# A change to a kernel

A Trainium2 kernel in raw Bass. Each change is traced through the code before it is run; then its result is given, and at the end why.

## The inputs

The reference program's inputs, by name, type and shape:

~~~text
x: float32 [8192, 128]
adj: float32 [8192, 8192]
L0_gnn_edge_index: int32 [2, 100]
L0_gnn_L: float32 [2, 2]
L0_gnn_mass: float32 [8192]
L0_gnn_evals0: float32 [64]
L0_gnn_evals1: float32 [128]
L0_gnn_diffusion_time: float32 [2, 128]
L1_gnn_Wq: float32 [128, 128]
L1_gnn_bq: float32 [128]
L1_gnn_Wk: float32 [128, 128]
L1_gnn_bk: float32 [128]
L1_gnn_Wv: float32 [128, 128]
L1_gnn_bv: float32 [128]
L1_gnn_Ws: float32 [128, 128]
L1_gnn_bs: float32 [128]
L1_gnn_Wb: float32 [384, 1]
~~~

## The kernel

This version passes the check below. Parts that the changes do not touch are left out, as marked.

~~~python
from contextlib import ExitStack
import numpy as np
import concourse.bass as bass
from concourse import mybir
F32 = mybir.dt.float32
BF16 = mybir.dt.bfloat16
U32 = mybir.dt.uint32
I32 = mybir.dt.int32
ALU = mybir.AluOpType
ACT = mybir.ActivationFunctionType
AX_X = mybir.AxisListType.X
P = 128
N = 8192
C = 128
T = N // P
V0, V1 = 64, 128
H, HC = 4, 32
BANK = 512
HALF = N // 2
NBUF = 4
EPS = 1e-5
SCALE = float(1.0 / np.sqrt(np.float32(HC)))
FAR = 1e30
CREDIT = 1
SEG = 1024
SEGS = HALF // SEG
NCAND = N // SEG * 8
SLOTS = [k - 1 for k, tiles in ((29, 1), (16, 1), (15, 1), (14, 2), (13, 4), (12, 4), (11, 7), (10, 8), (9, 9), (8, 9),
                            (7, 8), (6, 5), (5, 3), (4, 2)) for _ in range(tiles)]
assert len(SLOTS) == T and SLOTS == sorted(SLOTS, reverse=True)
FEWEST, NCLS = 4, 16
MOST = FEWEST + NCLS - 1
ROW = 260
AT_COL, AT_VAL, AT_ID = C, C + NCAND, C + 2 * NCAND
WIDE0 = [sum(SLOTS[:j]) + j for j in range(T + 1)]
RING = 3
WAYS_SLOTS = {ways: [sum(SLOTS[j % ways:j + 1:ways]) for j in range(T)] for ways in (2, RING)}
def runs(key):
    out = []
    for j in range(T):
        if j and key(j) == key(j - 1):
            out[-1][1] += 1
        else:
            out.append([j, 1])
    return out
def for_tiles(eng, body, ways, step=None, per=None):
    if ways == 2:
        parts = runs(lambda j: (SLOTS[j], SLOTS[min(j + 2, T - 1)], j >= T - 2, j < 4))
    else:
        parts = runs(lambda j: (SLOTS[j], j < 4))
    for first, tiles in parts:
        turns = tiles // ways if tiles >= 2 * ways else 0
        if turns:
            assert first >= 2 * ways
            with eng.Fori(0, turns) as turn:
                if step:
                    step.enter(turn, sum(per(first + k) for k in range(ways)))
                for k in range(ways):
                    body(first + k, turn)
                if step:
                    step.leave(turns)
        for j in range(first + ways * turns, first + tiles):
            body(j, 0)
class Steps:
    def __init__(self, eng, sem, carrier=None):
        self.eng, self.sem, self.base, self.turn, self.k, self.carrier = eng, sem, 0, None, 0, carrier
    def __call__(self, ins, carry=False):
        self.k += 1
        ins.then_inc(self.sem, 1)
        past = self.base if self.turn is None else self.turn * self.per + self.base
        self.eng.wait_ge(self.sem, past + self.k)
        if carry and self.turn is not None:
            self.eng.sem_inc(self.carrier, 1)
    def enter(self, turn, per):
        self.base += self.k
        self.turn, self.per, self.k = turn, per, 0
    def leave(self, turns):
        assert self.k == self.per, (self.k, self.per)
        self.base += turns * self.per
        self.turn, self.k = None, 0
def build_program(nc, x, adj, mass, evals0, evals1, diff_time, Wq, bq, bq_row, Wk, bk, bk_row, Wv, bv, Ws, bs, Wb, out):
    with ExitStack() as ctx:
        def sb(name, shape, dt=F32):
            return ctx.enter_context(nc.sbuf_tensor(name, shape, dt))
        def sem(name):
            return ctx.enter_context(nc.semaphore(name))
        keep = nc.dram_tensor("kept_rows", [N, 2 * C], F32, kind="Internal").ap()
        records = nc.dram_tensor("records", [N, ROW], F32, kind="Internal").ap()
        y_table = nc.dram_tensor("y_table", [N, C], F32, kind="Internal").ap()
        kv_table = nc.dram_tensor("kv_table", [N, 2 * C], F32, kind="Internal").ap()
        xsq_rows = nc.dram_tensor("xsq_rows", [N, 5 * C], F32, kind="Internal").ap()
        REC = T * ROW
# ... lines 93 to 98 left out
        adj0 = N + REC
# ... lines 100 to 102 left out
        free_at = [0]
        def carve(words):
            free_at[0] += words
            return arena[:, free_at[0] - words:free_at[0]]
        KMAX = SLOTS[0]
# ... lines 108 to 110 left out
        free_at[0] = adj0
        y_prod = [carve(SLOTS[b] * C) for b in range(2)]
        assert free_at[0] <= adj0 + N
        free_at[0] = 0
        drawn_kv = [carve((SLOTS[b] + 1) * 2 * C) for b in range(RING)]
        qk_prod = carve((KMAX + 1) * C)
        ev_prod = [carve((SLOTS[b] + 1) * C) for b in range(RING)]
        pre_all = carve(N).rearrange("p (t c) -> p t c", c=C)
        assert free_at[0] >= adj0 + N
        cols_all = carve(WIDE0[T]).bitcast(U32)
        valid_all = carve(WIDE0[T])
        lower_all = carve(WIDE0[T])
        xsqkv = [carve(5 * C) for b in range(2)]
        xsq_in = [carve(3 * C) for b in range(RING)]
        catf = [carve(3 * C) for b in range(RING)]
        out_rows = [carve(C) for b in range(RING)]
        att = carve(C)
        logits = carve((KMAX + 1) * H)
        assert free_at[0] <= 3 * N + REC
        ident = sb("ident", [P, P])
# ... lines 131 to 138 left out
        b_all = sb("b_all", [P, 4 * C])
        bq_col = sb("bq_col", [P, 1])
        bk_col = sb("bk_col", [P, 1])
        Wb_rows = sb("Wb_rows", [P, 3 * C])
        xm = [sb(f"xm{b}", [P, C]) for b in range(NBUF)]
        minus_half = sb("minus_half", [P, 1])
# ... lines 145 to 151 left out
        rstd = sb("rstd", [P, 1])
# ... lines 153 to 157 left out
        cat = sb("cat", [P, 3 * C])
# ... lines 159 to 187 left out
        top = sb("top", [P, 32])
        draw_cols = [sb(f"draw_cols{b}", [P, KMAX], U32) for b in range(2)]
        weight = [sb(f"weight{b}", [P, KMAX]) for b in range(2)]
        stats = sb("stats", [P, 6])
        mom = sb("mom", [P, 2])
        root = sb("root", [P, 1])
        mean_all = sb("mean_all", [P, T])
        var_all = sb("var_all", [P, T])
        eps_col = sb("eps_col", [P, 1])
        draw2_cols = [sb(f"draw2_cols{b}", [P, KMAX], U32) for b in range(RING)]
        draw_id = [sb(f"draw_id{b}", [P, 1], U32) for b in range(RING)]
        diag = sb("diag", [P, T])
        small = sb("small", [P, 24])
        rstd_all = sb("rstd_all", [P, T])
        NHOT = NCLS * T
        hot = junk[1][:, 0:NHOT]
        up = arena[:, adj0:adj0 + NHOT]
        place = arena[:, adj0 + NHOT:adj0 + 2 * NHOT]
        no_rows = sb("no_rows", [P, BANK], BF16)
        bank = [ctx.enter_context(nc.psum_tensor(f"bank{b}", [P, BANK], F32)) for b in range(8)]
# ... lines 208 to 242 left out
        inv_ready = sem("inv_ready")
# ... lines 244 to 249 left out
        N_CONST = 16
        N_READY = 2 * SEGS + 4 + 2 * NCLS
        carried = sem("carried")
# ... lines 253 to 270 left out
        fast_step = sem("fast_step")
# ... lines 272 to 279 left out
        rowT_psum = sem("rowT_psum")
        rowT_ready = sem("rowT_ready")
        lin_ready = sem("lin_ready")
        lin_used = sem("lin_used")
# ... lines 284 to 287 left out
        xsq_back = [sem(f"xsq_back{b}") for b in range(RING)]
        cols_back = [sem(f"cols_back{b}") for b in range(RING)]
        drawn2 = [sem(f"drawn2{b}") for b in range(RING)]
        drawn2_used = sem("drawn2_used")
        xr_copied = sem("xr_copied")
        arg_ready = sem("arg_ready")
        e_ready = sem("e_ready")
        z_ready = sem("z_ready")
        ez_ready = sem("ez_ready")
        blended = sem("blended")
        power_ready = sem("power_ready")
        final_ready = sem("final_ready")
        final_stored = [sem(f"final_stored{b}") for b in range(RING)]
        def dense_sync(sp):
            sp.wait_ge(adj_summed, 2 * T)
            with sp.Fori(0, T) as t:
                for half in range(2):
                    sp.wait_ge(turned_psum[1], (t * 8 + 4 * half - 4 if half else t * 8) + CREDIT)
                    sp.dma_start(adj_buf[half], adj[bass.ds(t * P, P), half * HALF:(half + 1) * HALF])\
                      .then_inc(block_landed[half], 16)
                sp.wait_ge(x1_ready, t + CREDIT)
                sp.dma_start(x_tile[:], x[bass.ds(t * P, P), :]).then_inc(x_landed, 16)
                sp.wait_ge(kept_ready, t + 1 + CREDIT)
                sp.dma_start(keep[bass.ds(t * P, P), :], kept[:]).then_inc(kept_stored, 16)
            sp.wait_ge(kept_stored, 16 * T + CREDIT)
            with sp.Fori(0, T) as t:
# ... lines 314 to 323 left out
        def dense_pool(pool):
            with pool.Fori(0, T) as t:
                pool.wait_ge(var_ready, t + 1)
                pool.tensor_tensor(rstd[:], moments[:, 1:2], minus_half[:], ALU.pow).then_inc(rstd_ready, 1)
            with pool.Fori(0, T) as t:
                pool.wait_ge(var2_ready, t + 1)
                pool.tensor_tensor(rstd[:], moments[:, 1:2], minus_half[:], ALU.pow).then_inc(rstd2_ready, 1)
# ... lines 331 to 351 left out
                def add_group(j):
                    pe.wait_ge(turned_sbuf[j % 2], t * 8 + (j // 2 + 1) + CREDIT)
                    for i in range(4):
                        m = 4 * j + i
                        mm = pe.matmul(bank[2][:, 0:C], turned[j % 2][:, i * P:(i + 1) * P], y_rows[:, m, :],
                                       start=m == 0, stop=m == T - 1)
                    mm.then_inc(turned_used[j % 2], 1)
                    return mm
# ... lines 360 to 389 left out
                    def add_values(j):
                        pe.wait_ge(p_sbuf[j % 2], u * 8 + (j // 2 + 1) + CREDIT)
                        for i in range(4):
                            m = 4 * j + i
                            mm = pe.matmul(bank[2][:, 0:HC], turned[j % 2][:, i * P:(i + 1) * P],
                                           v_rows[:, m, h * HC:(h + 1) * HC], start=m == 0, stop=m == T - 1)
                        mm.then_inc(p_used[j % 2], 1)
                        return mm
# ... lines 398 to 411 left out
            def normalise(src, dst, asked, given, count):
                step(dve.reduce_sum(moments[:, 0:1], src, AX_X))
                step(dve.tensor_scalar(moments[:, 0:1], moments[:, 0:1], 1.0 / C, None, ALU.mult))
                step(dve.tensor_scalar(centred[:], src, moments[:, 0:1], None, ALU.subtract))
                step(dve.scalar_tensor_tensor(out=squares[:], in0=centred[:], scalar=1.0, in1=centred[:],
                                              op0=ALU.mult, op1=ALU.mult, accum_out=moments[:, 1:2]))
                dve.tensor_scalar(moments[:, 1:2], moments[:, 1:2], 1.0 / C, EPS, ALU.mult, ALU.add).then_inc(asked, 1)
                dve.wait_ge(given, count)
                return dve.tensor_scalar(dst, centred[:], rstd[:], None, ALU.mult)
# ... lines 421 to 493 left out
        def at(first, turn, ways=2):
            return first + ways * turn
        def stored(first, turn, ways=2):
            return 16 * (first // ways) + 16 * turn
        def gathered(first, turn, ways):
            return 16 * SLOTS[first] * turn + 16 * WAYS_SLOTS[ways][first]
        def own_and_slots(first, turn, ways):
            return bass.ds(WIDE0[first] + ways * (SLOTS[first] + 1) * turn, SLOTS[first] + 1)
        def slots_of(first, turn, ways):
            return bass.ds(WIDE0[first] + 1 + ways * (SLOTS[first] + 1) * turn, SLOTS[first])
        def carry(eng, carrier, turn):
            if not isinstance(turn, int):
                eng.sem_inc(carrier, 1)
        def sparse_sync(sp):
# ... lines 508 to 512 left out
            def load_cols(first, turn):
                b, t = first % RING, at(first, turn, RING)
                if first >= RING:
                    sp.wait_ge(drawn2_used, t - (RING - 1))
                carry(sp, carried_sp, turn)
                sp.dma_start(draw2_cols[b][:, 0:SLOTS[first]], cols_all[:, slots_of(first, turn, RING)])\
                  .then_inc(cols_back[b], 16)
            def load_rows(first, turn):
                b, t = first % RING, at(first, turn, RING)
                rows = bass.ds(t * P, P)
                sp.dma_start(drawn_kv[b][:, 0:2 * C], xsq_rows[rows, 3 * C:]).then_inc(xsq_back[b], 16)
                if first >= RING:
                    sp.wait_ge(blended, t - (RING - 1))
                carry(sp, carried_sp, turn)
                sp.dma_start(xsq_in[b], xsq_rows[rows, 0:3 * C]).then_inc(xsq_back[b], 16)
            def load(first, turn):
                if first >= RING:
                    load_cols(first, turn)
                load_rows(first, turn)
# ... lines 532 to 539 left out
        def gather(pool, table, cols, s, to, done):
            pool.indirect_dma_start(out=to, out_offset=None, in_=table,
                                    in_offset=bass.IndirectOffsetOnAxis(ap=cols[:, s:s + 1], axis=0)).then_inc(done, 16)
        def scatter(pool, table, ids, of, done):
            pool.indirect_dma_start(out=table, out_offset=bass.IndirectOffsetOnAxis(ap=ids, axis=0), in_=of,
                                    in_offset=None).then_inc(done, 16)
        def sparse_pool(pool):
# ... lines 547 to 551 left out
            def store_kv(first, turn):
                p = first % 2
                pool.wait_ge(lin_used, at(first, turn) + 1)
                carry(pool, carried_pool, turn)
                scatter(pool, kv_table, draw_id[p][:], xsqkv[p][:, 3 * C:], kv_stored[p])
            def draw(first, turn):
                p = first % 2
                pool.wait_ge(draw_ready, at(first, turn) + 1)
                if first >= 2:
                    pool.wait_ge(drawn_used, at(first, turn) - 1)
                carry(pool, carried_pool, turn)
                for s in range(SLOTS[first]):
                    gather(pool, y_table, draw_cols[p], s, drawn_y[p][:, s * C:(s + 1) * C], drawn[p])
                if first >= 2:
                    store_kv(first - 2, turn)
# ... lines 567 to 569 left out
            for p in range(2):
                pool.wait_ge(kv_stored[p], 16 * (T // 2))
            def power(first, turn):
                t = at(first, turn, RING)
                pool.wait_ge(blended, t + 1)
                pool.tensor_tensor(rstd_all[:, bass.ds(t, 1)], var_all[:, bass.ds(t, 1)], minus_half[:], ALU.pow)\
                    .then_inc(power_ready, 1)
            def store_out(first, turn):
                b = first % RING
                pool.wait_ge(final_ready, at(first, turn, RING) + 1)
                carry(pool, carried_pool, turn)
                scatter(pool, out, draw_id[b][:], out_rows[b], final_stored[b])
            def draw2(first, turn):
                b = first % RING
                pool.wait_ge(cols_back[b], stored(first, turn, RING) + 16)
                carry(pool, carried_pool, turn)
                for s in range(SLOTS[first]):
                    gather(pool, kv_table, draw2_cols[b], s, drawn_kv[b][:, (s + 1) * 2 * C:(s + 2) * 2 * C], drawn2[b])
                if first >= 3:
                    power(first - 3, turn)
                if first >= 4:
                    store_out(first - 4, turn)
# ... lines 592 to 596 left out
        def sparse_scalar(act):
            def store_xsq(first, turn):
                p, t = first % 2, at(first, turn)
                act.wait_ge(lin_used, t + 1)
                act.dma_start(xsq_rows[bass.ds(t * P, P), :], xsqkv[p]).then_inc(xsq_stored[p], 16)
            def layer0(first, turn):
                t = at(first, turn)
                act.wait_ge(mean_ready, t + 1)
                act.activation(root[:], mom[:, 1:2], ACT.Sqrt, bias=eps_col[:]).then_inc(root_ready, 1)
                if first >= 1:
                    store_xsq(first - 1, turn)
                act.wait_ge(rowT_psum, t + 1)
                act.activation(x1T[:], bank[4][:, 0:P], ACT.Copy).then_inc(rowT_ready, 1)
            for_tiles(act, layer0, 2)
            store_xsq(T - 1, 0)
            def exp_z(first, turn):
                act.wait_ge(z_ready, at(first, turn, RING) + 1)
                act.activation(small[:, 20:21], small[:, 16:17], ACT.Exp, scale=-1.0).then_inc(ez_ready, 1)
            def layer1(first, turn):
                b, t = first % RING, at(first, turn, RING)
                act.wait_ge(xsq_back[b], 2 * stored(first, turn, RING) + 32)
                act.activation(catf[b][:, C:2 * C], xsq_in[b][:, C:2 * C], ACT.Copy).then_inc(xr_copied, 1)
                act.wait_ge(arg_ready, t + 1)
                e = logits[:, 0:(SLOTS[first] + 1) * H]
                act.activation(e, e, ACT.Exp).then_inc(e_ready, 1)
                if first >= 1:
                    exp_z(first - 1, turn)
            for_tiles(act, layer1, RING)
            exp_z(T - 1, 0)
        def sparse_tensor(pe):
            def layer0(first, turn):
                p, t = first % 2, at(first, turn)
                pe.wait_ge(drawn_used, t + 1)
                for s in range(SLOTS[first]):
                    pe.matmul(bank[p][:, 0:C], ident[:], y_prod[p][:, s * C:(s + 1) * C], start=s == 0, stop=False)
                pe.matmul(bank[p][:, 0:C], ident[:], rec[:, t, 0:C], start=False, stop=True).then_inc(pre_ready, 1)
                pe.wait_ge(row_ready, t + 1)
                pe.transpose(bank[4][:, 0:P], xsqkv[p][:, 0:C], ident[:]).then_inc(rowT_psum, 1)
                pe.wait_ge(rowT_ready, t + 1)
                pe.matmul(bank[6 + p][:], x1T[:], W_all[:], start=True, stop=True).then_inc(lin_ready, 1)
            for_tiles(pe, layer0, 2)
            def layer1(first, turn):
                b = first % RING
                pe.wait_ge(drawn2_used, at(first, turn, RING) + 1)
                for s in range(SLOTS[first] + 1):
                    mm = pe.matmul(bank[b][:, 0:C], ident[:], ev_prod[b][:, s * C:(s + 1) * C], start=s == 0,
                                   stop=s == SLOTS[first])
                mm.then_inc(att_ready, 1)
            for_tiles(pe, layer1, RING)
        def sparse_vector(dve):
            step = Steps(dve, fast_step, carried)
            def wide(ap, n):
                return ap.unsqueeze(2).to_broadcast([P, ap.shape[1], n])
            def over(ap, n):
                return ap.unsqueeze(1).to_broadcast([P, n, ap.shape[1]])
            def fill(first, turn):
                p, t, K = first % 2, at(first, turn), SLOTS[first]
                rounds = -(-K // 8)
                dve.wait_ge(record_back, t * 16 + 16)
                step(dve.scalar_tensor_tensor(out=codes[0][:], in0=rec[:, t, AT_VAL:AT_VAL + NCAND], scalar=0.0,
                                              in1=rec[:, t, AT_COL:AT_COL + NCAND], op0=ALU.is_gt, op1=ALU.mult))
                step(dve.scalar_tensor_tensor(out=codes[0][:], in0=rec[:, t, AT_COL:AT_COL + NCAND],
                                              scalar=rec[:, t, AT_ID + 1:AT_ID + 2], in1=codes[0][:],
                                              op0=ALU.not_equal, op1=ALU.mult), True)
                held = codes[0]
                for r in range(rounds):
                    eight = top[:, 8 * r:8 * r + 8]
                    step(dve.max(eight, held[:]), r + 1 < rounds)
                    if r + 1 < rounds:
                        rest = codes[1 + r % 2]
                        step(dve.match_replace(rest[:], eight, held[:], 0.0), True)
                        held = rest
                same = match[:, 0:K * NCAND].rearrange("p (s c) -> p s c", c=NCAND)
                step(dve.tensor_tensor(same, wide(top[:, 0:K], NCAND), over(codes[0][:], K), ALU.is_equal))
                step(dve.tensor_tensor(same, same, over(rec[:, t, AT_VAL:AT_VAL + NCAND], K), ALU.mult))
                dve.tensor_reduce(weight[p][:, 0:K], same, AX_X, ALU.add)
                at_slots = slots_of(first, turn, 2)
                dve.tensor_scalar(valid_all[:, at_slots], top[:, 0:K], 0.0, None, ALU.is_gt)
                dve.tensor_scalar(lower_all[:, at_slots], top[:, 0:K], 0.0, -FAR, ALU.is_equal, ALU.mult)
                dve.tensor_copy(id_all[:, bass.ds(t, 1)], rec[:, t, AT_ID:AT_ID + 1])
                step(dve.tensor_scalar(draw_cols[p][:, 0:K], top[:, 0:K], 1.0, 0.0, ALU.subtract, ALU.max))
                dve.tensor_copy(cols_all[:, at_slots], draw_cols[p][:, 0:K]).then_inc(draw_ready, 1)
            def weigh_y(first, turn):
                p, t, K = first % 2, at(first, turn), SLOTS[first]
                dve.wait_ge(drawn[p], gathered(first, turn, 2))
                dve.tensor_tensor(y_prod[p][:, 0:K * C].rearrange("p (s c) -> p s c", c=C),
                                  drawn_y[p][:, 0:K * C].rearrange("p (s c) -> p s c", c=C),
                                  wide(weight[p][:, 0:K], C), ALU.mult).then_inc(drawn_used, 1)
            def measure(first, turn):
                dve.wait_ge(pre_ready, at(first, turn) + 1)
                carry(dve, carried, turn)
                step(dve.bn_stats(stats[:], bank[first % 2][:, 0:C]), True)
                dve.bn_aggr(mom[:], stats[:]).then_inc(mean_ready, 1)
            def take_lin(first, turn):
                p, t = first % 2, at(first, turn)
                dve.wait_ge(lin_ready, t + 1)
                if first >= 2:
                    dve.wait_ge(kv_stored[p], stored(first, turn))
                dve.tensor_copy(draw_id[p][:], id_all[:, bass.ds(t, 1)])
                dve.tensor_tensor(xsqkv[p][:, C:], bank[6 + p][:], b_all[:], ALU.add).then_inc(lin_used, 1)
            def normalise_x1(first, turn):
                p, t = first % 2, at(first, turn)
                dve.wait_ge(root_ready, t + 1)
                if first >= 2:
                    dve.wait_ge(xsq_stored[p], stored(first, turn))
                step(dve.reciprocal(rstd[:], root[:]))
                dve.tensor_scalar(xsqkv[p][:, 0:C], bank[p][:, 0:C], mom[:, 0:1], rstd[:], ALU.subtract, ALU.mult)\
                   .then_inc(row_ready, 1)
            def layer0(first, turn):
                weigh_y(first, turn)
                if first + 2 < T:
                    fill(first + 2, turn)
                measure(first, turn)
                if first >= 1:
                    take_lin(first - 1, turn)
                normalise_x1(first, turn)
            for t in range(T):
                dve.scalar_tensor_tensor(out=rec[:, t, 0:C], in0=y_rows[:, t, :], scalar=diag[:, t:t + 1],
                                         in1=rec[:, t, 0:C], op0=ALU.mult, op1=ALU.add).then_inc(own_added, 1)
            dve.wait_ge(y_stored, 16 * 4)
            dve.wait_ge(own_added, T)
            dve.memset(valid_all, 1.0)
            step(dve.memset(lower_all, 0.0))
            fill(0, 0)
            fill(1, 0)
            for_tiles(dve, layer0, 2, step, lambda first: 6 + 2 * -(-SLOTS[first + 2] // 8))
            take_lin(T - 1, 0)
            def score(first, turn):
                b, K = first % RING, SLOTS[first] + 1
                at_slots = own_and_slots(first, turn, RING)
                dve.wait_ge(drawn2[b], gathered(first, turn, RING))
                dve.wait_ge(xsq_back[b], 2 * stored(first, turn, RING) + 32)
                kv = drawn_kv[b][:, 0:K * 2 * C].rearrange("p (s c) -> p s c", c=2 * C)
                qk = qk_prod[:, 0:K * C]
                step(dve.tensor_tensor(qk.rearrange("p (s c) -> p s c", c=C), kv[:, :, 0:C],
                                       over(xsq_in[b][:, 2 * C:], K), ALU.mult))
                lg = logits[:, 0:K * H]
                lg3 = lg.rearrange("p (s h) -> p s h", h=H)
                lgT = lg.rearrange("p (s h) -> p h s", h=H)
                step(dve.tensor_reduce(lg, qk.rearrange("p (x c) -> p x c", c=HC), AX_X, ALU.add))
                step(dve.scalar_tensor_tensor(out=lg3, in0=lg3, scalar=SCALE, in1=wide(lower_all[:, at_slots], H),
                                              op0=ALU.mult, op1=ALU.add))
                step(dve.tensor_reduce(small[:, 0:H], lgT, AX_X, ALU.max))
                dve.tensor_tensor(lg3, lg3, over(small[:, 0:H], K), ALU.subtract).then_inc(arg_ready, 1)
            def weigh_v(first, turn):
                b, t, K = first % RING, at(first, turn, RING), SLOTS[first] + 1
                kv = drawn_kv[b][:, 0:K * 2 * C].rearrange("p (s c) -> p s c", c=2 * C)
                lg3 = logits[:, 0:K * H].rearrange("p (s h) -> p s h", h=H)
                dve.wait_ge(e_ready, t + 1)
                step(dve.tensor_tensor(lg3, lg3, wide(valid_all[:, own_and_slots(first, turn, RING)], H), ALU.mult))
                dve.tensor_tensor(
                    ev_prod[b][:, 0:K * C].rearrange("p (s h c) -> p s h c", h=H, c=HC),
                    kv[:, :, C:].rearrange("p s (h c) -> p s h c", c=HC),
                    lg3.unsqueeze(3).to_broadcast([P, K, H, HC]), ALU.mult).then_inc(drawn2_used, 1)
                step(dve.tensor_reduce(small[:, 4:8], lg3.rearrange("p s h -> p h s"), AX_X, ALU.add))
                step(dve.scalar_tensor_tensor(out=small[:, 8:12], in0=small[:, 4:8], scalar=0.0, in1=small[:, 4:8],
                                              op0=ALU.is_equal, op1=ALU.add))
                dve.reciprocal(small[:, 12:16], small[:, 8:12]).then_inc(inv_ready, 1)
            def gate(first, turn):
                b, t = first % RING, at(first, turn, RING)
                dve.wait_ge(inv_ready, t + 1)
                dve.wait_ge(att_ready, t + 1)
                step(dve.tensor_tensor(catf[b][:, 0:C].rearrange("p (c h) -> p h c", h=H),
                                       bank[b][:, 0:C].rearrange("p (h c) -> p h c", h=H),
                                       wide(small[:, 12:16], HC), ALU.mult))
                dve.wait_ge(xr_copied, t + 1)
                step(dve.tensor_tensor(catf[b][:, 2 * C:], catf[b][:, 0:C], catf[b][:, C:2 * C], ALU.subtract))
                dve.scalar_tensor_tensor(out=cat[:], in0=catf[b], scalar=1.0, in1=Wb_rows[:], op0=ALU.mult,
                                         op1=ALU.mult, accum_out=small[:, 16:17]).then_inc(z_ready, 1)
            def blend(first, turn):
                b, t = first % RING, at(first, turn, RING)
                dve.wait_ge(ez_ready, t + 1)
                step(dve.tensor_scalar(small[:, 21:22], small[:, 20:21], 1.0, None, ALU.add))
                step(dve.reciprocal(small[:, 22:23], small[:, 21:22]))
                step(dve.scalar_tensor_tensor(out=att, in0=catf[b][:, 2 * C:], scalar=small[:, 22:23],
                                              in1=catf[b][:, 0:C], op0=ALU.mult, op1=ALU.subtract))
                step(dve.tensor_tensor(pre_all[:, t, :], xsq_in[b][:, 0:C], att, ALU.subtract), True)
                step(dve.bn_stats(stats[:], pre_all[:, t, :]), True)
                step(dve.bn_aggr(mom[:], stats[:]))
                dve.tensor_copy(mean_all[:, bass.ds(t, 1)], mom[:, 0:1])
                dve.tensor_scalar(var_all[:, bass.ds(t, 1)], mom[:, 1:2], EPS, None, ALU.add).then_inc(blended, 1)
            def finish(first, turn):
                b, t = first % RING, at(first, turn, RING)
                dve.wait_ge(power_ready, t + 1)
                if first >= RING:
                    dve.wait_ge(final_stored[b], stored(first, turn, RING))
                dve.tensor_copy(draw_id[b][:], id_all[:, bass.ds(t, 1)])
                dve.tensor_scalar(out_rows[b], pre_all[:, t, :], mean_all[:, bass.ds(t, 1)],
                                  rstd_all[:, bass.ds(t, 1)], ALU.subtract, ALU.mult).then_inc(final_ready, 1)
            def layer1(first, turn):
                score(first, turn)
                if first >= 1:
                    gate(first - 1, turn)
                weigh_v(first, turn)
                if first >= 1:
                    blend(first - 1, turn)
                if first >= 3:
                    finish(first - 3, turn)
            for_tiles(dve, layer1, RING, step, lambda first: 15)
            gate(T - 1, 0)
            finish(T - 3, 0)
            blend(T - 1, 0)
            finish(T - 2, 0)
            finish(T - 1, 0)
        block = ctx.enter_context(nc.Block())
        @block.sync
# ... lines 803 to 816 left out
            def load_block(h, g, b):
                rows = bass.ds((g * NBUF + b) * P, P)
                sp.dma_start(adj_buf[b], adj[rows, h * HALF:(h + 1) * HALF]).then_inc(adj_landed[b], 16)
# ... lines 820 to 874 left out
            def file(h, g, b):
                t = g * NBUF + b
                pool.wait_ge(cand_ready, g * NBUF + (h * T + b + 1))
                pool.sem_inc(carried_pool, 1)
                at = h * SEGS * 8
                step(pool.tensor_copy(cand_float[:], cand_col[b][:]))
                step(pool.tensor_tensor(rec[:, t, AT_COL + at:AT_COL + at + SEGS * 8], cand_float[:], seg_start[h][:],
                                        ALU.add))
                pool.tensor_copy(rec[:, t, AT_VAL + at:AT_VAL + at + SEGS * 8], cand_val[b][:]).then_inc(cand_used, 1)
# ... lines 884 to 900 left out
            def weigh(g, b):
                t = g * NBUF + b
                act.activation(xm[b][:], rec[:, t, 0:C], ACT.Copy, scale=mass_sb[:, bass.ds(t, 1)])\
                   .then_inc(xm_ready, 1)
            def count(h, g, b):
                t = g * NBUF + b
                act.wait_ge(adj_landed[b], g * 16 + 16 * (h * (T // NBUF) + 1))
                done = g * NBUF + (h * T + b)
                if h or b or not isinstance(g, int):
                    act.wait_ge(counted, done)
                act.activation(junk[0], adj_buf[b], ACT.Sign, accum_out=n_pos[:, h, bass.ds(t, 1)])
                act.activation(junk[1], adj_buf[b], ACT.Relu, scale=-1.0, accum_out=n_neg[:, h, bass.ds(t, 1)])\
                   .then_inc(counted, 1)
# ... lines 914 to 940 left out
            def add_block(h, g, b, first, last):
                pe.wait_ge(adj_landed[b], g * 16 + 16 * (h * (T // NBUF) + 1))
                pe.wait_ge(xm_ready, g * NBUF + (h * T + b + 1))
                for k in range(8):
                    if h and first:
                        pe.wait_ge(y_scaled, k + 1)
                    mm = pe.matmul(bank[k][:], xm[b][:], adj_buf[b][:, k * BANK:(k + 1) * BANK],
                                   start=first, stop=last)
                mm.then_inc(adj_summed, 1)
# ... lines 950 to 984 left out
        def _(dve):
# ... lines 986 to 1034 left out
            NB = NCLS * T // BANK
# ... lines 1036 to 1072 left out
_INS = ["x", "adj", "L0_gnn_mass", "L0_gnn_evals0", "L0_gnn_evals1", "L0_gnn_diffusion_time",
        "L1_gnn_Wq", "L1_gnn_bq", "L1_gnn_bq_row", "L1_gnn_Wk", "L1_gnn_bk", "L1_gnn_bk_row", "L1_gnn_Wv", "L1_gnn_bv",
        "L1_gnn_Ws", "L1_gnn_bs", "L1_gnn_Wb"]
def kernel(**inputs):
# ... lines 1077 to 1083 left out
    for name in _INS:
# ... lines 1085 to 1089 left out
        args.append(nc.dram_tensor(f"in_{name}_dram", a.shape, _mybir.dt.from_np(a.dtype), kind="ExternalInput").ap())
    args.append(nc.dram_tensor("out_dram", (N, C), F32, kind="ExternalOutput").ap())
# ... lines 1092 to 1095 left out
~~~

## The check

Each version is built for the chip and then run in the instruction-level simulator with its race detector on. The run must end, and the outputs must be finite and agree with the reference within bounds. A version can fail by a data race, a semaphore race, a deadlock, NaN or inf, wrong values, a read of memory that it has not written, or a refusal by the build. The simulator fills memory that was never written with NaN and refuses most reads of bytes that still belong to an earlier tile.

## Change 1, to the kernel above

~~~diff
--- before.py
+++ after.py
@@ -71,6 +71,13 @@
         self.eng.wait_ge(self.sem, past + self.k)
         if carry and self.turn is not None:
             self.eng.sem_inc(self.carrier, 1)
+    def mark(self, ins):
+        self.k += 1
+        ins.then_inc(self.sem, 1)
+        return self.k
+    def need(self, place):
+        past = self.base if self.turn is None else self.turn * self.per + self.base
+        self.eng.wait_ge(self.sem, past + place)
     def enter(self, turn, per):
         self.base += self.k
         self.turn, self.per, self.k = turn, per, 0
@@ -115,14 +122,12 @@
         drawn_kv = [carve((SLOTS[b] + 1) * 2 * C) for b in range(RING)]
         qk_prod = carve((KMAX + 1) * C)
         ev_prod = [carve((SLOTS[b] + 1) * C) for b in range(RING)]
-        pre_all = carve(N).rearrange("p (t c) -> p t c", c=C)
-        assert free_at[0] >= adj0 + N
+        free_at[0] = max(free_at[0], adj0 + N)
         cols_all = carve(WIDE0[T]).bitcast(U32)
-        valid_all = carve(WIDE0[T])
         lower_all = carve(WIDE0[T])
         xsqkv = [carve(5 * C) for b in range(2)]
-        xsq_in = [carve(3 * C) for b in range(RING)]
-        catf = [carve(3 * C) for b in range(RING)]
+        rows_in = [carve(4 * C) for b in range(RING)]
+        summed = [carve(C) for b in range(RING)]
         out_rows = [carve(C) for b in range(RING)]
         att = carve(C)
         logits = carve((KMAX + 1) * H)
@@ -191,14 +196,13 @@
         stats = sb("stats", [P, 6])
         mom = sb("mom", [P, 2])
         root = sb("root", [P, 1])
-        mean_all = sb("mean_all", [P, T])
-        var_all = sb("var_all", [P, T])
+        mean_var = [sb(f"mean_var{b}", [P, 2]) for b in range(RING)]
+        inv_root = [sb(f"inv_root{b}", [P, 1]) for b in range(RING)]
         eps_col = sb("eps_col", [P, 1])
         draw2_cols = [sb(f"draw2_cols{b}", [P, KMAX], U32) for b in range(RING)]
         draw_id = [sb(f"draw_id{b}", [P, 1], U32) for b in range(RING)]
         diag = sb("diag", [P, T])
         small = sb("small", [P, 24])
-        rstd_all = sb("rstd_all", [P, T])
         NHOT = NCLS * T
         hot = junk[1][:, 0:NHOT]
         up = arena[:, adj0:adj0 + NHOT]
@@ -289,10 +293,10 @@
         cols_back = [sem(f"cols_back{b}") for b in range(RING)]
         drawn2 = [sem(f"drawn2{b}") for b in range(RING)]
         drawn2_used = sem("drawn2_used")
-        xr_copied = sem("xr_copied")
         arg_ready = sem("arg_ready")
         e_ready = sem("e_ready")
         z_ready = sem("z_ready")
+        aggregated = sem("aggregated")
         ez_ready = sem("ez_ready")
         blended = sem("blended")
         power_ready = sem("power_ready")
@@ -524,7 +528,7 @@
                 if first >= RING:
                     sp.wait_ge(blended, t - (RING - 1))
                 carry(sp, carried_sp, turn)
-                sp.dma_start(xsq_in[b], xsq_rows[rows, 0:3 * C]).then_inc(xsq_back[b], 16)
+                sp.dma_start(rows_in[b][:, C:], xsq_rows[rows, 0:3 * C]).then_inc(xsq_back[b], 16)
             def load(first, turn):
                 if first >= RING:
                     load_cols(first, turn)
@@ -570,9 +574,9 @@
             for p in range(2):
                 pool.wait_ge(kv_stored[p], 16 * (T // 2))
             def power(first, turn):
-                t = at(first, turn, RING)
-                pool.wait_ge(blended, t + 1)
-                pool.tensor_tensor(rstd_all[:, bass.ds(t, 1)], var_all[:, bass.ds(t, 1)], minus_half[:], ALU.pow)\
+                b = first % RING
+                pool.wait_ge(blended, at(first, turn, RING) + 1)
+                pool.tensor_tensor(inv_root[b][:], mean_var[b][:, 1:2], minus_half[:], ALU.pow)\
                     .then_inc(power_ready, 1)
             def store_out(first, turn):
                 b = first % RING
@@ -613,14 +617,11 @@
                 act.wait_ge(z_ready, at(first, turn, RING) + 1)
                 act.activation(small[:, 20:21], small[:, 16:17], ACT.Exp, scale=-1.0).then_inc(ez_ready, 1)
             def layer1(first, turn):
-                b, t = first % RING, at(first, turn, RING)
-                act.wait_ge(xsq_back[b], 2 * stored(first, turn, RING) + 32)
-                act.activation(catf[b][:, C:2 * C], xsq_in[b][:, C:2 * C], ACT.Copy).then_inc(xr_copied, 1)
-                act.wait_ge(arg_ready, t + 1)
+                if first >= 1:
+                    exp_z(first - 1, turn)
+                act.wait_ge(arg_ready, at(first, turn, RING) + 1)
                 e = logits[:, 0:(SLOTS[first] + 1) * H]
                 act.activation(e, e, ACT.Exp).then_inc(e_ready, 1)
-                if first >= 1:
-                    exp_z(first - 1, turn)
             for_tiles(act, layer1, RING)
             exp_z(T - 1, 0)
         def sparse_tensor(pe):
@@ -631,7 +632,7 @@
                     pe.matmul(bank[p][:, 0:C], ident[:], y_prod[p][:, s * C:(s + 1) * C], start=s == 0, stop=False)
                 pe.matmul(bank[p][:, 0:C], ident[:], rec[:, t, 0:C], start=False, stop=True).then_inc(pre_ready, 1)
                 pe.wait_ge(row_ready, t + 1)
-                pe.transpose(bank[4][:, 0:P], xsqkv[p][:, 0:C], ident[:]).then_inc(rowT_psum, 1)
+                pe.transpose(bank[4][:, 0:P], xsqkv[p][:, 2 * C:3 * C], ident[:]).then_inc(rowT_psum, 1)
                 pe.wait_ge(rowT_ready, t + 1)
                 pe.matmul(bank[6 + p][:], x1T[:], W_all[:], start=True, stop=True).then_inc(lin_ready, 1)
             for_tiles(pe, layer0, 2)
@@ -671,7 +672,6 @@
                 step(dve.tensor_tensor(same, same, over(rec[:, t, AT_VAL:AT_VAL + NCAND], K), ALU.mult))
                 dve.tensor_reduce(weight[p][:, 0:K], same, AX_X, ALU.add)
                 at_slots = slots_of(first, turn, 2)
-                dve.tensor_scalar(valid_all[:, at_slots], top[:, 0:K], 0.0, None, ALU.is_gt)
                 dve.tensor_scalar(lower_all[:, at_slots], top[:, 0:K], 0.0, -FAR, ALU.is_equal, ALU.mult)
                 dve.tensor_copy(id_all[:, bass.ds(t, 1)], rec[:, t, AT_ID:AT_ID + 1])
                 step(dve.tensor_scalar(draw_cols[p][:, 0:K], top[:, 0:K], 1.0, 0.0, ALU.subtract, ALU.max))
@@ -693,14 +693,18 @@
                 if first >= 2:
                     dve.wait_ge(kv_stored[p], stored(first, turn))
                 dve.tensor_copy(draw_id[p][:], id_all[:, bass.ds(t, 1)])
-                dve.tensor_tensor(xsqkv[p][:, C:], bank[6 + p][:], b_all[:], ALU.add).then_inc(lin_used, 1)
+                dve.tensor_tensor(xsqkv[p].rearrange("p (a c) -> p a c", c=C)[:, 0:2, :],
+                                  bank[6 + p][:, 0:2 * C].rearrange("p (a c) -> p a c", c=C),
+                                  b_all[:, 0:2 * C].rearrange("p (a c) -> p a c", c=C), ALU.add)
+                dve.tensor_tensor(xsqkv[p][:, 3 * C:], bank[6 + p][:, 2 * C:], b_all[:, 2 * C:], ALU.add)\
+                   .then_inc(lin_used, 1)
             def normalise_x1(first, turn):
                 p, t = first % 2, at(first, turn)
                 dve.wait_ge(root_ready, t + 1)
                 if first >= 2:
                     dve.wait_ge(xsq_stored[p], stored(first, turn))
                 step(dve.reciprocal(rstd[:], root[:]))
-                dve.tensor_scalar(xsqkv[p][:, 0:C], bank[p][:, 0:C], mom[:, 0:1], rstd[:], ALU.subtract, ALU.mult)\
+                dve.tensor_scalar(xsqkv[p][:, 2 * C:3 * C], bank[p][:, 0:C], mom[:, 0:1], rstd[:], ALU.subtract, ALU.mult)\
                    .then_inc(row_ready, 1)
             def layer0(first, turn):
                 weigh_y(first, turn)
@@ -715,88 +719,128 @@
                                          in1=rec[:, t, 0:C], op0=ALU.mult, op1=ALU.add).then_inc(own_added, 1)
             dve.wait_ge(y_stored, 16 * 4)
             dve.wait_ge(own_added, T)
-            dve.memset(valid_all, 1.0)
             step(dve.memset(lower_all, 0.0))
             fill(0, 0)
             fill(1, 0)
             for_tiles(dve, layer0, 2, step, lambda first: 6 + 2 * -(-SLOTS[first + 2] // 8))
             take_lin(T - 1, 0)
-            def score(first, turn):
-                b, K = first % RING, SLOTS[first] + 1
-                at_slots = own_and_slots(first, turn, RING)
+            def layer1(first, turn):
+                b, t, K = first % RING, at(first, turn, RING), SLOTS[first] + 1
+                gated, blended_now = first >= 1, first >= 2
                 dve.wait_ge(drawn2[b], gathered(first, turn, RING))
                 dve.wait_ge(xsq_back[b], 2 * stored(first, turn, RING) + 32)
                 kv = drawn_kv[b][:, 0:K * 2 * C].rearrange("p (s c) -> p s c", c=2 * C)
                 qk = qk_prod[:, 0:K * C]
-                step(dve.tensor_tensor(qk.rearrange("p (s c) -> p s c", c=C), kv[:, :, 0:C],
-                                       over(xsq_in[b][:, 2 * C:], K), ALU.mult))
                 lg = logits[:, 0:K * H]
                 lg3 = lg.rearrange("p (s h) -> p s h", h=H)
                 lgT = lg.rearrange("p (s h) -> p h s", h=H)
-                step(dve.tensor_reduce(lg, qk.rearrange("p (x c) -> p x c", c=HC), AX_X, ALU.add))
-                step(dve.scalar_tensor_tensor(out=lg3, in0=lg3, scalar=SCALE, in1=wide(lower_all[:, at_slots], H),
-                                              op0=ALU.mult, op1=ALU.add))
-                step(dve.tensor_reduce(small[:, 0:H], lgT, AX_X, ALU.max))
+                multiplied = step.mark(dve.tensor_tensor(
+                    qk.rearrange("p (s c) -> p s c", c=C), kv[:, :, 0:C], over(rows_in[b][:, 2 * C:3 * C], K), ALU.mult))
+                if blended_now:
+                    one_more = add_one(t - 2)
+                step.need(multiplied)
+                dotted = step.mark(dve.tensor_reduce(lg, qk.rearrange("p (x c) -> p x c", c=HC), AX_X, ALU.add))
+                if blended_now:
+                    step.need(one_more)
+                    inverted = invert()
+                if gated:
+                    scaled = scale_out(first - 1, turn)
+                if blended_now:
+                    step.need(inverted)
+                    mixed = mix(first - 2)
+                step.need(dotted)
+                masked = step.mark(dve.scalar_tensor_tensor(
+                    out=lg3, in0=lg3, scalar=SCALE, in1=wide(lower_all[:, own_and_slots(first, turn, RING)], H),
+                    op0=ALU.mult, op1=ALU.add))
+                if gated:
+                    step.need(scaled)
+                    less = take_off(first - 1)
+                step.need(masked)
+                most = step.mark(dve.tensor_reduce(small[:, 0:H], lgT, AX_X, ALU.max))
+                if blended_now:
+                    step.need(mixed)
+                    whole = add_x1(first - 2)
+                step.need(most)
                 dve.tensor_tensor(lg3, lg3, over(small[:, 0:H], K), ALU.subtract).then_inc(arg_ready, 1)
-            def weigh_v(first, turn):
-                b, t, K = first % RING, at(first, turn, RING), SLOTS[first] + 1
-                kv = drawn_kv[b][:, 0:K * 2 * C].rearrange("p (s c) -> p s c", c=2 * C)
-                lg3 = logits[:, 0:K * H].rearrange("p (s h) -> p s h", h=H)
+                if gated:
+                    step.need(less)
+                    sum_z(first - 1)
+                if blended_now:
+                    step.need(whole)
+                    spread = measure_out(first - 2, turn)
                 dve.wait_ge(e_ready, t + 1)
-                step(dve.tensor_tensor(lg3, lg3, wide(valid_all[:, own_and_slots(first, turn, RING)], H), ALU.mult))
                 dve.tensor_tensor(
                     ev_prod[b][:, 0:K * C].rearrange("p (s h c) -> p s h c", h=H, c=HC),
                     kv[:, :, C:].rearrange("p s (h c) -> p s h c", c=HC),
                     lg3.unsqueeze(3).to_broadcast([P, K, H, HC]), ALU.mult).then_inc(drawn2_used, 1)
-                step(dve.tensor_reduce(small[:, 4:8], lg3.rearrange("p s h -> p h s"), AX_X, ALU.add))
-                step(dve.scalar_tensor_tensor(out=small[:, 8:12], in0=small[:, 4:8], scalar=0.0, in1=small[:, 4:8],
-                                              op0=ALU.is_equal, op1=ALU.add))
-                dve.reciprocal(small[:, 12:16], small[:, 8:12]).then_inc(inv_ready, 1)
-            def gate(first, turn):
+                total = step.mark(dve.tensor_reduce(small[:, 4:8], lgT, AX_X, ALU.add))
+                if blended_now:
+                    step.need(spread)
+                    aggregate(first - 2, turn)
+                step.need(total)
+                dve.reciprocal(small[:, 12:16], small[:, 4:8]).then_inc(inv_ready, 1)
+                if blended_now:
+                    add_eps(first - 2, turn)
+                if first >= 3:
+                    finish(first - 3, turn)
+            def add_one(t):
+                dve.wait_ge(ez_ready, t + 1)
+                return step.mark(dve.tensor_scalar(small[:, 21:22], small[:, 20:21], 1.0, None, ALU.add))
+            def invert():
+                return step.mark(dve.reciprocal(small[:, 22:23], small[:, 21:22]))
+            def scale_out(first, turn):
                 b, t = first % RING, at(first, turn, RING)
                 dve.wait_ge(inv_ready, t + 1)
                 dve.wait_ge(att_ready, t + 1)
-                step(dve.tensor_tensor(catf[b][:, 0:C].rearrange("p (c h) -> p h c", h=H),
-                                       bank[b][:, 0:C].rearrange("p (h c) -> p h c", h=H),
-                                       wide(small[:, 12:16], HC), ALU.mult))
-                dve.wait_ge(xr_copied, t + 1)
-                step(dve.tensor_tensor(catf[b][:, 2 * C:], catf[b][:, 0:C], catf[b][:, C:2 * C], ALU.subtract))
-                dve.scalar_tensor_tensor(out=cat[:], in0=catf[b], scalar=1.0, in1=Wb_rows[:], op0=ALU.mult,
-                                         op1=ALU.mult, accum_out=small[:, 16:17]).then_inc(z_ready, 1)
-            def blend(first, turn):
-                b, t = first % RING, at(first, turn, RING)
-                dve.wait_ge(ez_ready, t + 1)
-                step(dve.tensor_scalar(small[:, 21:22], small[:, 20:21], 1.0, None, ALU.add))
-                step(dve.reciprocal(small[:, 22:23], small[:, 21:22]))
-                step(dve.scalar_tensor_tensor(out=att, in0=catf[b][:, 2 * C:], scalar=small[:, 22:23],
-                                              in1=catf[b][:, 0:C], op0=ALU.mult, op1=ALU.subtract))
-                step(dve.tensor_tensor(pre_all[:, t, :], xsq_in[b][:, 0:C], att, ALU.subtract), True)
-                step(dve.bn_stats(stats[:], pre_all[:, t, :]), True)
-                step(dve.bn_aggr(mom[:], stats[:]))
-                dve.tensor_copy(mean_all[:, bass.ds(t, 1)], mom[:, 0:1])
-                dve.tensor_scalar(var_all[:, bass.ds(t, 1)], mom[:, 1:2], EPS, None, ALU.add).then_inc(blended, 1)
+                return step.mark(dve.tensor_tensor(rows_in[b][:, 0:C].rearrange("p (c h) -> p h c", h=H),
+                                                   bank[b][:, 0:C].rearrange("p (h c) -> p h c", h=H),
+                                                   wide(small[:, 12:16], HC), ALU.mult))
+            def take_off(first):
+                rows = rows_in[first % RING]
+                return step.mark(dve.tensor_tensor(rows[:, 2 * C:3 * C], rows[:, 0:C], rows[:, C:2 * C], ALU.subtract))
+            def sum_z(first):
+                dve.scalar_tensor_tensor(out=cat[:], in0=rows_in[first % RING][:, 0:3 * C], scalar=1.0, in1=Wb_rows[:],
+                                         op0=ALU.mult, op1=ALU.mult, accum_out=small[:, 16:17]).then_inc(z_ready, 1)
+            def mix(first):
+                rows = rows_in[first % RING]
+                return step.mark(dve.scalar_tensor_tensor(out=att, in0=rows[:, 2 * C:3 * C], scalar=small[:, 22:23],
+                                                          in1=rows[:, 0:C], op0=ALU.mult, op1=ALU.subtract))
+            def add_x1(first):
+                b = first % RING
+                return step.mark(dve.tensor_tensor(summed[b], rows_in[b][:, 3 * C:], att, ALU.subtract))
+            def measure_out(first, turn):
+                return step.mark(dve.bn_stats(stats[:], summed[first % RING]))
+            def aggregate(first, turn):
+                carry(dve, carried, turn)
+                dve.bn_aggr(mean_var[first % RING][:], stats[:]).then_inc(aggregated, 1)
+            def add_eps(first, turn):
+                var = mean_var[first % RING][:, 1:2]
+                dve.wait_ge(aggregated, at(first, turn, RING) + 1)
+                dve.tensor_scalar(var, var, EPS, None, ALU.add).then_inc(blended, 1)
             def finish(first, turn):
                 b, t = first % RING, at(first, turn, RING)
                 dve.wait_ge(power_ready, t + 1)
                 if first >= RING:
                     dve.wait_ge(final_stored[b], stored(first, turn, RING))
                 dve.tensor_copy(draw_id[b][:], id_all[:, bass.ds(t, 1)])
-                dve.tensor_scalar(out_rows[b], pre_all[:, t, :], mean_all[:, bass.ds(t, 1)],
-                                  rstd_all[:, bass.ds(t, 1)], ALU.subtract, ALU.mult).then_inc(final_ready, 1)
-            def layer1(first, turn):
-                score(first, turn)
-                if first >= 1:
-                    gate(first - 1, turn)
-                weigh_v(first, turn)
-                if first >= 1:
-                    blend(first - 1, turn)
-                if first >= 3:
-                    finish(first - 3, turn)
-            for_tiles(dve, layer1, RING, step, lambda first: 15)
-            gate(T - 1, 0)
-            finish(T - 3, 0)
-            blend(T - 1, 0)
-            finish(T - 2, 0)
+                dve.tensor_scalar(out_rows[b], summed[b], mean_var[b][:, 0:1], inv_root[b][:], ALU.subtract, ALU.mult)\
+                   .then_inc(final_ready, 1)
+            def close(gate, blend):
+                if gate is not None:
+                    step.need(scale_out(gate, 0))
+                    step.need(take_off(gate))
+                    sum_z(gate)
+                step.need(add_one(blend))
+                step.need(invert())
+                step.need(mix(blend))
+                step.need(add_x1(blend))
+                step.need(measure_out(blend, 0))
+                aggregate(blend, 0)
+                add_eps(blend, 0)
+                finish(blend - 1, 0)
+            for_tiles(dve, layer1, RING, step, lambda first: 12)
+            close(T - 1, T - 2)
+            close(None, T - 1)
             finish(T - 1, 0)
         block = ctx.enter_context(nc.Block())
         @block.sync
~~~

### Trace

1. The hunks, in order.
- `Steps`: adds `mark` (increment only) and `need(place)` (wait only).
- Arena: `pre_all` and `valid_all` go; `rows_in` (4C) replaces `xsq_in` and `catf`; `summed` (C) is new; the assert becomes a `max`.
- Small tensors: `mean_var[b]` and `inv_root[b]` (RING each) replace `mean_all`, `var_all`, `rstd_all`.
- Semaphores: `xr_copied` goes, `aggregated` comes.
- sync: the row load targets `rows_in[b][:, C:]`.
- pool: `power` reads `mean_var[b][:, 1:2]`, writes `inv_root[b]`.
- scalar: the xr copy goes; `exp_z(first - 1)` moves ahead of the logits exponential.
- tensor: the transpose reads `xsqkv[p][:, 2 * C:3 * C]`.
- vector layer 0: `fill` loses its valid write; `take_lin` splits in two; x1 moves to 2C:3C.
- vector layer 1: `score`, `weigh_v`, `gate`, `blend` become an interleaved `layer1` with blend two tiles late; `close` handles the tail; 12 steps per tile.

2. Row layout. `bank[6 + p]` columns 0:2C (xr, q) go to `xsqkv` 0:2C, columns 2C:4C (k, v) to 3C:5C, and x1 to 2C:3C. Loading columns 0:3C into `rows_in[b][:, C:]` puts xr at C:2C, q at 2C:3C, x1 at 3C:4C. The score multiplies by 2C:3C (q), `take_off` subtracts C:2C (xr), and `add_x1` reads 3C: (x1). `take_off` overwrites q one iteration after its last read. Each name agrees with the bytes. `store_kv` and the own-row load still use 3C:, which still hold k and v.

3. Does dropping `valid_all` change values? An empty slot gets `lower_all` = -1e30, the own slot keeps 0 from the memset, and the maximum is therefore finite. The exponential of an empty slot is 0 and the sum is at least about 1, so the guard against a zero sum is not needed. `lower_all` is set before `fill(0, 0)`, under `step`. This closes.

4. Step count in a full tile: multiplied, one_more, dotted, inverted, scaled, mixed, masked, less, most, whole, spread, total make 12, matching `lambda first: 12`. Loops start at `first >= 6`, so both conditional groups are always present there. `leave` asserts the same count.

5. Read-after-write on the vector engine. The Trainium skill says same-engine program order does not make such a read safe without a semaphore. `dotted` follows `step.need(multiplied)`; `invert` follows `need(one_more)`; `mix` follows `need(inverted)`; `add_x1` follows `need(mixed)`; `measure_out` follows `need(whole)`; `aggregate` follows `need(spread)`; `add_eps` waits on `aggregated`. `finish` waits on `power_ready`, which follows `blended`. All the dependent reads inside the iteration have a wait.

6. Can the later blend deadlock the ring? At t = 30, vector `add_eps(28)` raises `blended` to 29. Sync's `load_rows(31)` waits `blended >= 29`, so it follows iteration 30, and iteration 31 consumes it. Pool's `draw2(31)` issues its gathers first, then `power(28)` waits for `blended` 29, again iteration 30. `finish(28)` in iteration 31 needs that power. `store_out(27)` waits on `finish(27)`, from iteration 30. No cycle is visible; sparse_pool and sparse_sync are partly left out.

7. Ring buffers. `summed[b]` of tile 28 replaces tile 25's, whose `finish(25)` ran in iteration 28, before iteration 30's write. `mean_var[b]` was read by `power(25)`, and `finish(25)` waited for it. `inv_root[b]` is rewritten by `power(28)` after `blended` 29, which follows `finish(25)` on the vector queue. `rows_in[b]` is reloaded after `blended`, past the last `add_x1` read. These close.

8. One irregularity: in the loop the old code put a carrier increment between a step's wait and `bn_stats`; `measure_out` has none after `step.need(whole)`, while `aggregate` keeps one. The printed lines do not say what the carrier is required for, since other register waits stand directly before instructions. No finding rests on it.

9. The shared single columns `small[:, 16:17]` and `small[:, 20:21]`, in a middle iteration t = 30. `add_one(28)` waits `ez_ready >= 29` and reads column 20. Later `sum_z(29)` writes column 16 and raises `z_ready` to 30. Scalar, in its iteration 30, runs `exp_z(29)`, which waits `z_ready >= 30` and writes column 20. The read of column 20 precedes the release of its next writer, with `need(one_more)` between. Column 16 is likewise safe, since `exp_z(28)` was met through `ez_ready` 29. Scalar waits for z before `arg_ready`, and vector raises both before waiting on `e_ready`, so this pair does not deadlock.

10. The last iteration, t = 63. `add_one(61)` reads column 20; `sum_z(62)` raises `z_ready` to 63; scalar runs `exp_z(62)`, which writes exp(-z62) to column 20 and raises `ez_ready` to 63. Tile 62's value now sits in column 20, to be read only in `close`.

11. The tail, `close(T - 1, T - 2)` = `close(63, 62)`. Does it keep the order of step 9? Its lines run `step.need(scale_out(gate, 0))`, `step.need(take_off(gate))`, `sum_z(gate)`, and only then `step.need(add_one(blend))`. So `sum_z(63)` raises `z_ready` to 64 before `add_one(62)` reads column 20. Scalar stands at `exp_z(T - 1, 0)` after its loop: `act.wait_ge(z_ready, 64)`, then a write of `small[:, 20:21]`. The wait in `add_one(62)` is `ez_ready >= 63`, already met by `exp_z(62)`. Nothing makes scalar wait for that read, and nothing makes the read wait for `ez_ready` 64. The read of tile 62's value and the write of tile 63's value are unordered. If the write lands first, tile 62 is mixed with tile 63's gate.

12. Correcting any thought that vector order covers it: the writer is the scalar engine, and the Trainium skill describes engines as unsynchronised except through semaphores. The increment from `sum_z(63)` precedes the read in program order and so cannot cover it. The second call, `close(None, 63)`, has no gate and waits `ez_ready >= 64`; it is sound.

13. Weighing. Layouts, step counts, masking and the steady loop hold; the missing carrier before `bn_stats` remains a small build risk that the text cannot settle. The unordered pair in the tail exists on every run, whichever access comes first, and a race detector should report it before any output comparison. The forecast is a data race on `small[:, 20:21]` between `exp_z(63)` and `add_one(62)`.

Verdict before the run: it fails with a data race (chance of passing: 6 in 100).

### Result

The version failed with a data race.

~~~text
RaceCondition: Single-core race (core 0)
WRITE(small) without proper synchronization with prior op READ(small) which is DVE instruction #3661, but this WRITE is only synchronized with DVE instructions through #3660.
Prior Instruction I-14848 : DVE TensorScalarPtr wait:S[ez_ready]>=63 out=[dt.float32@small_set+21:[[24, 128], [1, 1]]] in=[dt.float32@small_set+20:[[24, 128], [1, 1]], 1] op0=AluOpType.add reverse0=False op1=AluOpType.bypass reverse1=False apply_transpose=False is_tensor_scalar_addr=False is_scalar_tensor_tensor=False is_tensor_tensor_scan=False negate_second_output=False  update:S[fast_step]++1
Current Instruction I-5959 : ACT Activation wait:S[z_ready]>=64 out=[dt.float32@small_set+20:[[24, 128], [1, 1]]] in=[dt.float32@small_set+16:[[24, 128], [1, 1]], 0, -1, 0] func=ActivationFunctionType.Exp  update:S[ez_ready]++1
~~~

## Trying a fix

Step 11 found this: the message's `ez_ready` >= 63 read of small+20 is `add_one(62)`, and its `z_ready` >= 64 write is `exp_z(63)`. The read must precede `sum_z(63)` in `close`, which also orders that write of column 16 after `exp_z(62)` has read it.

~~~diff
--- before.py
+++ after.py
@@ -827,9 +827,9 @@
                    .then_inc(final_ready, 1)
             def close(gate, blend):
+                step.need(add_one(blend))
                 if gate is not None:
                     step.need(scale_out(gate, 0))
                     step.need(take_off(gate))
                     sum_z(gate)
-                step.need(add_one(blend))
                 step.need(invert())
                 step.need(mix(blend))
~~~

`add_one(62)` now reads column 20 and is waited for before `sum_z(63)` raises `z_ready` to 64. Its own wait, `ez_ready` >= 63, needs only `sum_z(62)`, so no cycle arises. The second `close` call keeps its order, and the step counts stay outside any loop. What remains is a fault in the pool or sync tail, partly left out, or another one that the race hid; a pass is likely. Chance of passing: 89 in 100.

The patched version passed the check.

The run confirms that the reordered `close` passes the check; the patched version was not run on a chip. The patch cures the fault and keeps the whole change. The wait that moves with the read adds no order between engines: `ez_ready` 63 was already met when iteration 63 passed its wait for `e_ready` 64. So the order named in "which also orders that write of column 16" held before the patch too: the wait for `e_ready` 64 already ordered `sum_z(63)` after `exp_z(62)`.

## Why change 1 failed

The rule, from the Trainium skill's architecture page, is that engines synchronise only through semaphores; an increment covers only what precedes it. Before the change, `blend(T - 2)` ran in the last `layer1`, ahead of `gate(T - 1, 0)`, so the read came before the increment that released its next writer.

A chip could be harmed: if the scalar write lands first, tile 62 is blended with tile 63's gate.

The trace in hindsight. The forecast was right, by the real cause. Step 11 decided it.

Step 8's doubt, "One irregularity", is settled for the check: the patched version keeps `measure_out` without a carrier increment, so the build does not refuse it. It also keeps the layout, the dropped `valid_all` and the step count of 12, so steps 2, 3 and 4 hold there.

Step 6 rested partly on the left-out lines of sparse_pool and sparse_sync, and the pass settles that doubt for the check.

To carry over. When a software pipeline's tail is written out separately, check for each shared single buffer that the last read still comes before the increment that releases its next writer, as in the loop body, or that another semaphore makes that writer wait for the read.
